# A change to a kernel

A Trainium2 kernel in Tile for eight cores. Each change is traced through the code before it is run; then its result is given, and at the end why.

## The inputs

From the reference program:

~~~python
kernel_name = 'mk_xattn_ffn_d1_seqx_r2_0ca223'
~~~

The reference program's inputs, by name, type and shape, before any split over the cores:

~~~text
x: bfloat16 [4, 1024, 1024]
ctx_1024: bfloat16 [4, 1024, 512]
L0_xattn_in_proj_w: bfloat16 [1024, 512]
L0_xattn_conv_w: bfloat16 [1024, 4]
L0_xattn_conv_b: bfloat16 [1024]
L0_xattn_x_proj_w: bfloat16 [64, 1024]
L0_xattn_dt_proj_w: bfloat16 [1024, 32]
L0_xattn_dt_proj_b: bfloat16 [1024]
L0_xattn_A_log: bfloat16 [1024, 16]
L0_xattn_D: bfloat16 [1024]
L0_ffn_W_base: bfloat16 [1024, 1024]
L0_ffn_b_base: bfloat16 [1024]
L0_ffn_W_router: bfloat16 [8, 1024]
L0_ffn_A_w: bfloat16 [8, 8, 1024]
L0_ffn_B_w: bfloat16 [8, 1024, 8]
~~~

## The kernel

This version passes the check below.

~~~python
from contextlib import ExitStack
from concourse import mybir, bass
from concourse.libnrt import PhysicalAddress, get_dma_mask_from_physical, logical_to_physical_core_id
AF = mybir.ActivationFunctionType
ALU = mybir.AluOpType
ET = mybir.EngineType
bf = mybir.dt.bfloat16
f32 = mybir.dt.float32
CHUNKS = [512, 256, 256]
STARTS = [0, 512, 768]
L = 1024
P = 128
def input_shard_spec():
    b = ("core_a", "core_b")
    return {
        "x": (b, None, None),
        "ctx_1024": (b, None, None),
        "L0_xattn_in_proj_w": ("hbm", None),
        "L0_xattn_conv_w": ("hbm", None),
        "L0_xattn_conv_b": ("hbm",),
        "L0_xattn_x_proj_w": (None, "hbm"),
        "L0_xattn_dt_proj_w": ("hbm", None),
        "L0_xattn_dt_proj_b": ("hbm",),
        "L0_xattn_A_log": ("hbm", None),
        "L0_xattn_D": ("hbm",),
    }
def kernel(tc, ins, outs):
    with ExitStack() as ctx:
        _body(ctx, tc, ins, outs)
def _body(ctx, tc, ins, outs):
    nc = tc.nc
    out = outs[0]
    x = ins["x"]
    NCH = len(CHUNKS)
    TM = max(CHUNKS)
    pid = nc.sync.partition_id()
    pid2 = nc.partition_id(engines={ET.SP, ET.Pool})
    hs = nc.sync.snap(pid % 2)
    hn = nc.sync.snap(1 - hs)
    hp_ = nc.tensor.snap(nc.tensor.partition_id() % 2)
    cst = ctx.enter_context(tc.sbuf_pool(name="cst", bufs=1))
    pa = ctx.enter_context(tc.sbuf_pool(name="pa", bufs=4))
    ph = ctx.enter_context(tc.sbuf_pool(name="ph", bufs=6))
    pc = ctx.enter_context(tc.sbuf_pool(name="pc", bufs=1))
    pw = ctx.enter_context(tc.sbuf_pool(name="pw", bufs=1))
    p2 = ctx.enter_context(tc.sbuf_pool(name="p2", bufs=2))
    psd = ctx.enter_context(tc.psum_pool(name="psd", bufs=2))
    psy = ctx.enter_context(tc.psum_pool(name="psy", bufs=2))
    psm = ctx.enter_context(tc.psum_pool(name="psm", bufs=2))
    def mm(out, lhsT, rhs, start, stop):
        nc.tensor.matmul(out, lhsT=lhsT, rhs=rhs, start=start, stop=stop, skip_group_check=True)
    wz = ph.tile([P, 512], bf, name="wz", tag="h")
    nc.vector.memset(wz[:], 0.0)
    wact = cst.tile([P, 2], f32, name="wact")
    nc.vector.memset(wact[:], 0.0)
    def pe_warm(n):
        wp = psm.tile([P, 512], f32, name="wp", tag="m")
        for _ in range(n):
            mm(wp[:], wz[:, 0:P], wz[:], True, True)
    def act_table(func):
        nc.scalar.activation(out=wact[:, 1:2], in_=wact[:, 0:1], func=func)
    ident = cst.tile([P, P], bf, name="ident")
    nc.gpsimd.memset(ident[:], 1.0)
    nc.gpsimd.affine_select(out=ident[:], in_=ident[:], pattern=[[1, P]], compare_op=ALU.is_equal,
                            fill=0.0, base=0, channel_multiplier=-1)
    ones = cst.tile([P, P], bf, name="ones")
    nc.vector.memset(ones[:], 1.0 / 1024.0)
    mhalf = cst.tile([P, 1], f32, name="mhalf")
    nc.vector.memset(mhalf[:], -0.5)
    al16 = cst.tile([P, 4, 16], bf, name="al16")
    nc.scalar.dma_start(out=al16[:], in_=ins["L0_xattn_A_log"][:, :].rearrange("(j p) n -> p j n", p=P))
    ipn = ph.tile([P, 4, 512], bf, name="ipn", tag="h")
    nc.sync.dma_start(out=ipn[:], in_=ins["L0_xattn_in_proj_w"][:, :].rearrange("(j p) d -> p j d", p=P))
    ctxn = [ph.tile([P, 4, 512], bf, name=f"ctxn{g}", tag="h") for g in range(2)]
    def ctx_load(g, n=1):
        nc.sync.dma_start(out=ctxn[g // 2][:, (g % 2) * 2:(g % 2) * 2 + 2 * n, :],
                          in_=ins["ctx_1024"][0, g * 256:(g + n) * 256, :].rearrange("(j p) d -> p j d", p=P))
    ctx_load(0)
    cw16 = cst.tile([P, 4, 4], bf, name="cw16")
    nc.sync.dma_start(out=cw16[:], in_=ins["L0_xattn_conv_w"][:, :].rearrange("(j p) k -> p j k", p=P))
    ctx_load(1)
    cb16 = cst.tile([P, 4], bf, name="cb16")
    nc.sync.dma_start(out=cb16[:], in_=ins["L0_xattn_conv_b"][:].rearrange("(j p) -> p j", p=P))
    xpn = p2.tile([64, 512], bf, name="xpn", tag="ot")
    nc.sync.dma_start(out=xpn[:], in_=ins["L0_xattn_x_proj_w"][:, :])
    dtn = cst.tile([P, 4, 32], bf, name="dtn")
    nc.sync.dma_start(out=dtn[:], in_=ins["L0_xattn_dt_proj_w"][:, :].rearrange("(j p) r -> p j r", p=P))
    db16 = cst.tile([P, 4], bf, name="db16")
    nc.sync.dma_start(out=db16[:], in_=ins["L0_xattn_dt_proj_b"][:].rearrange("(j p) -> p j", p=P))
    D16 = cst.tile([P, 4], bf, name="D16")
    nc.sync.dma_start(out=D16[:], in_=ins["L0_xattn_D"][:].rearrange("(j p) -> p j", p=P))
    ctx_load(2, 2)
    sz = cst.tile([P, 4, L], bf, name="sz")
    for j in range(4):
        nc.sync.dma_start(out=sz[:, j, :], in_=x[0, bass.ds(hs * 512 + j * P, P), :])
    ZR = P * 2048
    ZMAP = [0, 0, 0, 0, 0, 1, 2, 3]
    zer = ph.tile([P, 2048], bf, name="zer", tag="h")
    nc.gpsimd.memset(zer[:], 0.0)
    zreg = [nc.dram_tensor(f"zt{i}", [ZR + 2048], bf) for i in range(4)]
    zts = [zreg[k] for k in ZMAP]
    cds = nc.dram_tensor("cds", [16, L], bf)
    def zfill(i):
        nc.sync.dma_start(out=zreg[i][0:ZR].rearrange("(p f) -> p f", p=P), in_=zer[:])
    xnat = cst.tile([P, 4, 1024], bf, name="xnat")
    blk = 0
    blkof = {}
    for c in range(NCH):
        nb = CHUNKS[c] // 256
        for k in range(nb):
            blkof[(c, k)] = blk
            blk += 1
    def xnat_load(c, k):
        r0 = STARTS[c] + k * 128
        rows = bass.ds(hs * (CHUNKS[c] // 2) + r0, 128)
        b = blkof[(c, k)]
        nc.sync.dma_start(out=xnat[:, b, 0:512], in_=x[0, rows, bass.ds(hs * 512, 512)])
        nc.sync.dma_start(out=xnat[:, b, 512:1024], in_=x[0, rows, bass.ds(hn * 512, 512)])
    cbf = cst.tile([P, 4], f32, name="cbf")
    dbf = cst.tile([P, 4], f32, name="dbf")
    def casts():
        nc.vector.tensor_copy(out=cbf[:], in_=cb16[:])
        nc.vector.tensor_copy(out=dbf[:], in_=db16[:])
    Af = cst.tile([P, 4, 16], f32, name="Af")
    def a_prep():
        nc.scalar.activation(out=Af[:], in_=al16[:], func=AF.Exp)
        nc.vector.tensor_scalar(out=Af[:], in0=Af[:], scalar1=-1.0, scalar2=None, op0=ALU.mult)
    def evac(eng, out, in_):
        if eng == "A":
            nc.scalar.activation(out=out, in_=in_, func=AF.Copy)
        else:
            nc.vector.tensor_copy(out=out, in_=in_)
    cdg = cst.tile([P, 16, P], bf, name="cdg")
    nc.gpsimd.affine_select(out=cdg[:], in_=cw16[:].rearrange("p j k -> p (j k)").unsqueeze(2).to_broadcast([P, 16, P]),
                            pattern=[[0, 16], [1, P]], compare_op=ALU.is_equal, fill=0.0, base=0, channel_multiplier=-1)
    Ddg = cst.tile([P, 4, P], bf, name="Ddg")
    nc.gpsimd.affine_select(out=Ddg[:], in_=D16[:].unsqueeze(2).to_broadcast([P, 4, P]),
                            pattern=[[0, 4], [1, P]], compare_op=ALU.is_equal, fill=0.0, base=0, channel_multiplier=-1)
    ipT = cst.tile([P, 4, 512], bf, name="ipT")
    def ip_tr():
        pt = psd.tile([P, 4, 512], bf, name="pti", tag="db")
        for dk in range(4):
            for j in range(4):
                nc.tensor.transpose(pt[:, dk, j * P:(j + 1) * P], ipn[:, j, dk * P:(dk + 1) * P], ident[:])
        evac("D", ipT[:, 0:2, :], pt[:, 0:2, :])
        evac("A", ipT[:, 2:4, :], pt[:, 2:4, :])
    ctxT = pw.tile([P, 4, L], bf, name="ctxT", tag="wt")
    def ctx_tr(g, e0, e1):
        for d2 in range(2):
            pt = psm.tile([P, 2, 2, P], bf, name="pt2", tag="m")
            for d in range(2):
                dk = d2 * 2 + d
                for j in range(2):
                    nc.tensor.transpose(pt[:, d, j, :], ctxn[g // 2][:, (g % 2) * 2 + j, dk * P:(dk + 1) * P], ident[:])
            evac(e1 if d2 else e0, ctxT[:, d2 * 2:d2 * 2 + 2, g * 256:(g + 1) * 256], pt[:].rearrange("p d j t -> p d (j t)"))
    xpT = cst.tile([P, 4, 64], bf, name="xpT")
    dtT = cst.tile([32, 512], bf, name="dtT")
    def small_tr():
        pt = psm.tile([P, 4, 64], bf, name="pt3", tag="m")
        for j in range(4):
            nc.tensor.transpose(pt[:, j, :], xpn[:, j * P:(j + 1) * P], ident[0:64, 0:64])
        evac("D", xpT[:], pt[:])
        pt = psm.tile([32, 512], bf, name="pt4", tag="m")
        for j in range(4):
            nc.tensor.transpose(pt[:, j * P:(j + 1) * P], dtn[:, j, :], ident[:])
        evac("D", dtT[:], pt[:])
    zst = cst.tile([P, 4, 2, 6], f32, name="zst")
    zmv = cst.tile([P, 4, 2], f32, name="zmv")
    zrs = cst.tile([P, 4], f32, name="zrs")
    znb = cst.tile([P, 4], f32, name="znb")
    def z_stats(js):
        for j in js:
            for k in range(2):
                nc.vector.bn_stats(out=zst[:, j, k, :], in_=sz[:, j, k * 512:(k + 1) * 512])
            nc.vector.bn_aggr(out=zmv[:, j, :], in_=zst[:, j, :, :])
    def z_fin():
        nc.vector.tensor_scalar(out=zrs[:], in0=zmv[:, :, 1], scalar1=1e-5, scalar2=None, op0=ALU.add)
        nc.gpsimd.tensor_tensor(out=zrs[:], in0=zrs[:], in1=mhalf[:, 0:1].to_broadcast([P, 4]), op=ALU.pow)
    def z_fin2():
        nc.vector.scalar_tensor_tensor(out=znb[:], in0=zmv[:, :, 0], scalar=-1.0, in1=zrs[:], op0=ALU.mult, op1=ALU.mult)
    def z_silu(js):
        for j in js:
            nc.scalar.activation(out=sz[:, j, :], in_=sz[:, j, :], func=AF.Silu, scale=zrs[:, j:j + 1], bias=znb[:, j:j + 1])
    xdr = cst.tile([64, L], bf, name="xdr")
    ya = [cst.tile([P, 4, CHUNKS[c] // 2], bf, name=f"ya{c}") for c in range(NCH)]
    gat = nc.dram_tensor("gat", [4, L, 1024], bf)
    WTH = {}
    def wt_alloc():
        WTH["w"] = WT = pw.tile([P, 8, 1097], bf, name="WT", tag="wt")
        nc.gpsimd.memset(WT[:, :, 1096:1097], -1.0 / 1024.0)
    Bw = cst.tile([66, 1024], bf, name="Bw")
    CSb = cst.tile([P, 72], f32, name="CSb")
    nsend = 2 * sum(c // 256 for c in CHUNKS)
    cc = ctx.enter_context(tc.collective(
        replica_groups=[list(range(8))],
        shared_outs=[xdr[:], gat[:, :, :]] + [t[:] for t in ya], sems=3 + 2 * NCH + 2))
    sem_x = cc.sems[0:3]
    sem_y = cc.sems[3:3 + NCH]
    sem_o = cc.sems[3 + NCH:]
    def dest(arm, peer):
        me = arm.logical % 8
        dphys = logical_to_physical_core_id(arm.logical - me + peer, arm.node_id_4 & 1, trn_type="TRN2")
        dpa = PhysicalAddress.from_phys(dphys)
        return dict(pid=dpa.pnc, routing_id=dpa.rid, dma_engine_mask=get_dma_mask_from_physical(arm.pa.phys, dphys))
    S = [dict() for _ in range(NCH)]
    u = cst.tile([P, 4, L], bf, name="u")
    dl = cst.tile([P, 4, L], bf, name="dl")
    xT = cst.tile([P, 8, 512], bf, name="xT")
    XI, XD, DU, DG = {}, {}, {}, {}
    def fe_alloc(g):
        XI[g] = xin = ph.tile([P, 4, 515], bf, name="xin", tag="h")
        if g == 0:
            nc.gpsimd.memset(xin[:, :, 0:3], 0.0)
        else:
            nc.gpsimd.tensor_copy(out=xin[:, :, 0:3], in_=halo[:])
    HL = cst.tile([P, 4, 16], bf, name="HL")
    halo = cst.tile([P, 4, 3], bf, name="halo")
    def fe_in(g, o, N, ets, engs):
        c0 = g * 512
        for et in ets:
            pi = psm.tile([P, N], f32, name="pi", tag="m")
            for dk in range(4):
                mm(pi[:], ipT[:, dk, et * P:(et + 1) * P], ctxT[:, dk, c0 + o:c0 + o + N], dk == 0, dk == 3)
            evac(engs[et % 2], XI[g][:, et, 3 + o:3 + o + N], pi[:])
    def fe_in0(hf, pool, tag, engs):
        o = hf * 256
        tiles = [pool.tile([P, 2, 256], f32, name="pi0", tag=tag) for _ in range(2)]
        for q in range(2):
            for e in range(2):
                et = q * 2 + e
                for dk in range(4):
                    mm(tiles[q][:, e, :], ipT[:, dk, et * P:(et + 1) * P], ctxT[:, dk, o:o + 256], dk == 0 and e == 0, False)
            evac(engs[q], XI[0][:, q * 2:q * 2 + 2, 3 + o:259 + o], tiles[q][:])
    def fe_conv0(hf, pool, tag):
        o = hf * 256
        tiles = [pool.tile([P, 2, 256], f32, name="pv0", tag=tag) for _ in range(2)]
        for et in range(4):
            pv = tiles[et // 2]
            for k in range(4):
                mm(pv[:, et % 2, :], cdg[:, et * 4 + k, :], XI[0][:, et, o + k:o + k + 256], k == 0 and et % 2 == 0, False)
        for et in range(4):
            nc.scalar.activation(out=u[:, et, o:o + 256], in_=tiles[et // 2][:, et % 2, :], func=AF.Silu, bias=cbf[:, et:et + 1])
    def fe_dt0(hf, pool, tag):
        o = hf * 256
        tiles = [pool.tile([P, 2, 256], f32, name="pd0", tag=tag) for _ in range(2)]
        for et in range(4):
            pd = tiles[et // 2][:, et % 2, :]
            mm(pd, dtT[:, et * P:(et + 1) * P], XD[0][0:32, o:o + 256], et % 2 == 0, False)
            mm(pd, dtT[:, et * P:(et + 1) * P], xdr[0:32, o:o + 256], False, False)
        for et in range(4):
            nc.scalar.activation(out=dl[:, et, o:o + 256], in_=tiles[et // 2][:, et % 2, :], func=AF.Softplus, bias=dbf[:, et:et + 1])
    def fe_halo():
        nc.gpsimd.tensor_copy(out=halo[:], in_=XI[0][:, :, 512:515])
    def fe_conv(g, o, N, ets):
        c0 = g * 512 + o
        for et in ets:
            pv = psm.tile([P, N], f32, name="pv", tag="m")
            for k in range(4):
                mm(pv[:], cdg[:, et * 4 + k, :], XI[g][:, et, o + k:o + k + N], k == 0, k == 3)
            nc.scalar.activation(out=u[:, et, c0:c0 + N], in_=pv[:], func=AF.Silu, bias=cbf[:, et:et + 1])
    def fe_xd(g, o, N):
        c0 = g * 512 + o
        px = psm.tile([64, N], f32, name="px", tag="m")
        for et in range(4):
            mm(px[:], xpT[:, et, :], u[:, et, c0:c0 + N], et == 0, et == 3)
        if g not in XD:
            XD[g] = p2.tile([64, 512], bf, name="xd", tag="xd", bufs=1)
        evac("D" if g == 0 else "A", XD[g][:, o:o + N], px[:])
    def fe_send(g, o, N, si):
        c0 = g * 512 + o
        for arm in tc.SwitchCoreId([ET.Pool], n=256):
            me = arm.logical % 8
            cc.remote_dma(xdr[:, c0:c0 + N], XD[g][:, o:o + N], remote_sem=sem_x[si], **dest(arm, me ^ 1))
    def fe_recv(g, o, N, si):
        c0 = g * 512 + o
        cc.wait_inc(sem_x[si], 16, acquire=[xdr[:, c0:c0 + N]])
    def fe_bsum(g):
        c0 = g * 512
        XD["bc"] = bc = p2.tile([64, 512], bf, name="bc", tag="bc", bufs=1)
        nc.vector.tensor_tensor(out=bc[32:64, :], in0=XD[g][32:64, :], in1=xdr[32:64, c0:c0 + 512], op=ALU.add)
    def fe_cst(g):
        c0 = g * 512
        nc.sync.dma_start(out=cds[:, c0:c0 + 512], in_=XD["bc"][48:64, :])
    def fe_c(cs):
        for c in cs:
            T, cc0 = CHUNKS[c], STARTS[c]
            S[c]["Cb"] = Cb = pc.tile([P, 16, T], bf, name="Cb", tag=["Cb0", "Cb1", "Cb0"][c])
            q = 2048 // T
            for n in range(0, 16, q):
                nc.sync.dma_start(out=Cb[:, n:n + q, :], in_=cds[n:n + q, cc0:cc0 + T].unsqueeze(0).to_broadcast([P, q, T]))
    def fe_bdma(js):
        bc = XD["bc"]
        for j in js:
            dst = zts[j][0:P * 2049].rearrange("(p f) -> p f", f=2049)[:, 0:2048].rearrange("p (n t) -> n p t", t=P)[:, :, 0]
            nc.sync.dma_start(out=dst, in_=bc[32:48, (j % 4) * P:(j % 4 + 1) * P])
    def fe_bload(js):
        for j in js:
            DG[j] = dg = pc.tile([P, 2048], bf, name="dg", tag=f"dg{j % 6}")
            nc.sync.dma_start(out=dg[:], in_=zts[j][0:ZR].rearrange("(p f) -> p f", p=P))
    def fe_bt(hf):
        pb = psm.tile([P, 2, 64], f32, name="pb", tag="m")
        for j in range(2):
            o = (hf * 2 + j) * P
            mm(pb[:, j, :], XD[0][:, o:o + P], ident[0:64, 0:64], j == 0, False)
            mm(pb[:, j, :], xdr[:, o:o + P], ident[0:64, 0:64], False, True)
        XD["BT", hf] = BT = p2.tile([P, 2, 16], bf, name="BT", tag="BT")
        nc.vector.tensor_copy(out=BT[:], in_=pb[:, :, 32:48])
        for j in range(2):
            DG[hf * 2 + j] = pc.tile([P, 2048], bf, name="dg", tag=f"dg{hf * 2 + j}")
    def fe_bsel(hf, n, w):
        BT = XD["BT", hf]
        for j in range(2):
            nc.gpsimd.affine_select(out=DG[hf * 2 + j][:, n * P:(n + w) * P].rearrange("p (n t) -> p n t", t=P),
                                    in_=BT[:, j, n:n + w].unsqueeze(2).to_broadcast([P, w, P]),
                                    pattern=[[0, w], [1, P]], compare_op=ALU.is_equal, fill=0.0, base=0, channel_multiplier=-1)
    def fe_dt(g, o, N):
        c0 = g * 512 + o
        for et in range(4):
            pd = psm.tile([P, N], f32, name="pd", tag="m")
            mm(pd[:], dtT[:, et * P:(et + 1) * P], XD[g][0:32, o:o + N], True, False)
            mm(pd[:], dtT[:, et * P:(et + 1) * P], xdr[0:32, c0:c0 + N], False, True)
            nc.scalar.activation(out=dl[:, et, c0:c0 + N], in_=pd[:], func=AF.Softplus, bias=dbf[:, et:et + 1])
    def fe_du(g, o, N):
        c0 = g * 512 + o
        if g not in DU:
            DU[g] = ph.tile([P, 4, 512], bf, name="du", tag="h")
        for et in range(4):
            nc.vector.tensor_tensor(out=DU[g][:, et, o:o + N], in0=dl[:, et, c0:c0 + N], in1=u[:, et, c0:c0 + N], op=ALU.mult)
    def fe_xT(g, j0, eng):
        pt = psm.tile([P, 2, 512], bf, name="ptx", tag="m")
        for j in range(2):
            for et in range(4):
                nc.tensor.transpose(pt[:, j, et * P:(et + 1) * P], DU[g][:, et, (j0 + j) * P:(j0 + j + 1) * P], ident[:])
        evac(eng, xT[:, g * 4 + j0:g * 4 + j0 + 2, :], pt[:])
    def fe_ac(c):
        if c > 0:
            c0 = STARTS[c]
            S[c]["ac"] = ac = p2.tile([P, 4, 16], f32, name="ac", tag="ac")
            nc.vector.tensor_tensor(out=ac[:], in0=Af[:], in1=dl[:, :, c0:c0 + 1].to_broadcast([P, 4, 16]), op=ALU.mult)
            nc.scalar.activation(out=ac[:], in_=ac[:], func=AF.Exp)
    def sc_alloc(c):
        S[c]["yg"] = pw.tile([P, 2, 4, CHUNKS[c] // 2], bf, name="yg", tag=f"yg{c}")
    PIECES = []
    for c in range(NCH):
        nn = 2048 // CHUNKS[c]
        for et in range(4):
            for n0 in range(0, 16, nn):
                PIECES.append((c, et, n0, nn))
    NP = len(PIECES)
    AT, HT, HP, PY = {}, {}, {}, {}
    def p_clear(i):
        if i >= NP:
            return
        c, et, n0, nn = PIECES[i]
        AT[i] = pa.tile([P, nn, CHUNKS[c]], f32, name="a", tag="a")
        nc.gpsimd.memset(AT[i][:, :, 0:1], 0.0)
    def p_exp(i):
        if i >= NP:
            return
        c, et, n0, nn = PIECES[i]
        T = CHUNKS[c]
        for n in range(nn):
            nc.scalar.activation(out=AT[i][:, n, 1:T], in_=dl[:, et, STARTS[c] + 1:STARTS[c] + T], func=AF.Exp, scale=Af[:, et, n0 + n:n0 + n + 1])
    def hp_tile(c, et):
        if (c, et) not in HP:
            HP[(c, et)] = p2.tile([P, 16], bf, name="hp", tag="hp", bufs=6)
        return HP[(c, et)]
    def p_carry(i):
        c, et, n0, nn = PIECES[i]
        if c == NCH - 1:
            return
        T = CHUNKS[c]
        if i >= HL_FROM:
            hp = hp_tile(c + 1, et)
            nc.vector.tensor_tensor(out=hp[:, n0:n0 + nn].unsqueeze(2), in0=S[c + 1]["ac"][:, et, n0:n0 + nn].unsqueeze(2),
                                    in1=HT[i][:, :, T - 1:T], op=ALU.mult)
        else:
            nc.vector.tensor_copy(out=HL[:, et, n0:n0 + nn].unsqueeze(2), in_=HT[i][:, :, T - 1:T])
    def p_late_carry():
        for et in range((HL_FROM + 3) // 4):
            n1 = min(16, (HL_FROM - et * 4) * 4)
            hp = hp_tile(1, et)
            nc.vector.tensor_tensor(out=hp[:, 0:n1], in0=S[1]["ac"][:, et, 0:n1], in1=HL[:, et, 0:n1], op=ALU.mult)
    def p_scan(i, hf):
        c, et, n0, nn = PIECES[i]
        T = CHUNKS[c]
        nb, hn_, per = T // P, nn // 2, 512 // T
        if hf == 0:
            HT[i] = ph.tile([P, nn, T], bf, name="h", tag="h")
        db = psd.tile([P, hn_, T], f32, name="db", tag="db")
        for b in range(2):
            nA = n0 + hf * hn_ + b * per
            for j in range(nb):
                mm(db[:, b * per:(b + 1) * per, j * P:(j + 1) * P], xT[:, STARTS[c] // P + j, et * P:(et + 1) * P],
                   DG[STARTS[c] // P + j][:, nA * P:(nA + per) * P], j == 0, False)
            if c > 0:
                mm(db[:, b * per:(b + 1) * per, 0:1], ident[:], HP[(c, et)][:, nA:nA + per].unsqueeze(2), False, True)
        nc.vector.tensor_tensor_scan(
            out=HT[i][:, hf * hn_:(hf + 1) * hn_, :].rearrange("p n t -> p (n t)"),
            data0=AT[i][:, hf * hn_:(hf + 1) * hn_, :].rearrange("p n t -> p (n t)"),
            data1=db[:].rearrange("p n t -> p (n t)"), initial=0.0, op0=ALU.mult, op1=ALU.add)
    def p_mul(i):
        c, et, n0, nn = PIECES[i]
        T = CHUNKS[c]
        h = HT[i]
        eng = nc.vector if i in DVE_MUL else nc.gpsimd
        eng.tensor_tensor(out=h[:], in0=h[:], in1=S[c]["Cb"][:, n0:n0 + nn, :], op=ALU.mult)
    def p_sum(i):
        if not 0 <= i < NP:
            return
        c, et, n0, nn = PIECES[i]
        T = CHUNKS[c]
        if n0 == 0:
            PY[(c, et)] = py = psy.tile([P, T], f32, name="py", tag="y")
            mm(py[:], Ddg[:, et, :], u[:, et, STARTS[c]:STARTS[c] + T], True, False)
        py = PY[(c, et)]
        for n in range(nn):
            mm(py[:], ident[:], HT[i][:, n, :], False, n0 + n == 15)
    def p_gate(i):
        if not 0 <= i < NP:
            return
        c, et, n0, nn = PIECES[i]
        T, c0 = CHUNKS[c], STARTS[c]
        if n0 + nn == 16:
            nc.vector.tensor_tensor(out=S[c]["yg"][:, :, et, :], in0=PY[(c, et)][:].rearrange("p (a t) -> p a t", a=2),
                                    in1=sz[:, et, c0:c0 + T].rearrange("p (a t) -> p a t", a=2), op=ALU.mult)
    def ysl(c, i, t0, t1):
        if i < 4:
            return S[c]["yg"][:, bass.ds(hp_, 1), i, t0:t1].rearrange("p a t -> p (a t)")
        return ya[c][:, i - 4, t0:t1]
    def y_send(c):
        yg = S[c]["yg"]
        for arm in tc.SwitchCoreId([ET.Pool], n=256):
            me = arm.logical % 8
            cc.remote_dma(ya[c][:], yg[:, 1 - me % 2, :, :], remote_sem=sem_y[c], **dest(arm, me ^ 1))
    WS = {}
    def w_load(half):
        hv0 = hs if half == 0 else hn
        WS[half] = wn = pc.tile([P, 4, 1024], bf, name="wn", tag="Cb1")
        for j2 in range(2):
            r = bass.ds(hv0 * 512 + j2 * 256, 256)
            for q, hv in ((0, hs), (1, hn)):
                nc.sync.dma_start(out=wn[:, j2 * 2:j2 * 2 + 2, q * 512:(q + 1) * 512],
                                  in_=ins["L0_ffn_W_base"][r, bass.ds(hv * 512, 512)].rearrange("(j p) d -> p j d", p=P))
    def w_tr(jp):
        WT = WTH["w"]
        wn = WS[jp // 2]
        j0 = (jp % 2) * 2
        for k2 in range(2):
            pt = psm.tile([P, 4, 256], bf, name="ptw", tag="m")
            for k in range(4):
                for j in range(2):
                    nc.tensor.transpose(pt[:, k, j * P:(j + 1) * P], wn[:, j0 + j, (k2 * 4 + k) * P:(k2 * 4 + k + 1) * P], ident[:])
            evac("A", WT[:, k2 * 4:k2 * 4 + 4, jp * 256:(jp + 1) * 256], pt[:])
    def wr_load():
        WS["ran"] = ran = pc.tile([72, 1024], bf, name="ran", tag="dg4")
        for q, hv in ((0, hs), (1, hn)):
            nc.sync.dma_start(out=ran[0:8, q * 512:(q + 1) * 512], in_=ins["L0_ffn_W_router"][:, bass.ds(hv * 512, 512)])
            nc.sync.dma_start(out=ran[8:72, q * 512:(q + 1) * 512],
                              in_=ins["L0_ffn_A_w"][:, :, bass.ds(hv * 512, 512)].rearrange("e r d -> (e r) d"))
        WS["bwn"] = bwn = pc.tile([P, 8, 8, 8], bf, name="bwn", tag="dg5")
        for e in range(8):
            for q, hv in ((0, hs), (1, hn)):
                nc.sync.dma_start(out=bwn[:, q * 4:(q + 1) * 4, e, :],
                                  in_=ins["L0_ffn_B_w"][e, bass.ds(hv * 512, 512), :].rearrange("(j p) r -> p j r", p=P))
        for q, hv in ((0, hs), (1, hn)):
            nc.sync.dma_start(out=Bw[64:65, q * 512:(q + 1) * 512], in_=ins["L0_ffn_b_base"][bass.ds(hv * 512, 512)].unsqueeze(0))
    def wr_tr():
        WT = WTH["w"]
        ran, bwn = WS["ran"], WS["bwn"]
        pt = psm.tile([P, 8, 72], bf, name="ptr", tag="m")
        for k in range(8):
            nc.tensor.transpose(pt[:, k, :], ran[:, k * P:(k + 1) * P], ident[0:72, 0:72])
        evac("A", WT[:, :, 1024:1096], pt[:])
        pt = psm.tile([64, 8, P], bf, name="ptb", tag="m")
        for ob in range(8):
            nc.tensor.transpose(pt[:, ob, :], bwn[:, ob, :, :].rearrange("p e r -> p (e r)"), ident[:])
        nc.scalar.activation(out=Bw[0:64, :], in_=pt[:].rearrange("p a b -> p (a b)"), func=AF.Copy, scale=2.0)
    def w_cs():
        WT = WTH["w"]
        cs = p2.tile([1, 1024], bf, name="cs", tag="ot")
        for g in range(2):
            pcs = psm.tile([P, 512], f32, name="pcs", tag="m")
            for k in range(8):
                mm(pcs[:], ones[:], WT[:, k, g * 512:(g + 1) * 512], k == 0, k == 7)
            nc.scalar.activation(out=cs[:, g * 512:(g + 1) * 512], in_=pcs[0:1, :], func=AF.Copy, scale=1024.0)
        nc.sync.dma_start(out=Bw[65:66, :], in_=cs[:])
        pcs = psm.tile([P, 72], f32, name="pcs2", tag="m")
        for k in range(8):
            mm(pcs[:], ones[:], WT[:, k, 1024:1096], k == 0, k == 7)
        nc.scalar.activation(out=CSb[:], in_=pcs[:], func=AF.Copy, scale=1024.0)
    F = {}
    def ffn_x2(c, k, sqe="A"):
        b = blkof[(c, k)]
        f = F[(c, k)] = {}
        if k == 0:
            cc.wait_inc(sem_y[c], 16, acquire=[ya[c][:]])
        f["x2"] = x2 = p2.tile([P, 8, P], bf, name="x2", tag="x2", bufs=1)
        f["sq"] = sq = p2.tile([P, 8, P], bf, name="sq", tag="sq", bufs=1)
        for g in range(2):
            pp = psm.tile([P, 4, P], f32, name="pp", tag="m")
            for i in range(4):
                mm(pp[:, i, :], xnat[:, b, (g * 4 + i) * P:(g * 4 + i + 1) * P], ident[:], i == 0, False)
            for i in range(4):
                mm(pp[:, i, :], ident[:], ysl(c, g * 4 + i, k * P, (k + 1) * P), False, i == 3)
            evac("A", x2[:, g * 4:(g + 1) * 4, :], pp[:])
            if sqe == "A":
                nc.scalar.activation(out=sq[:, g * 4:(g + 1) * 4, :], in_=pp[:], func=AF.Square)
            else:
                nc.vector.tensor_tensor(out=sq[:, g * 4:(g + 1) * 4, :], in0=x2[:, g * 4:(g + 1) * 4, :], in1=x2[:, g * 4:(g + 1) * 4, :], op=ALU.mult)
    def ffn_pr(c, k):
        WT = WTH["w"]
        f = F[(c, k)]
        x2, sq = f["x2"], f["sq"]
        pr = psm.tile([P, 74], f32, name="pr", tag="m")
        for i in range(8):
            mm(pr[:, 0:73], x2[:, i, :], WT[:, i, 1024:1097], i == 0, False)
        for i in range(8):
            mm(pr[:, 73:74], sq[:, i, :], ones[:, 0:1], False, i == 7)
        ra = p2.tile([P, 74], f32, name="ra", tag="ra")
        nc.vector.tensor_copy(out=ra[:], in_=pr[:])
        nm = ra[:, 72:73]
        va = p2.tile([P, 2], f32, name="va", tag="va")
        nc.vector.scalar_tensor_tensor(out=va[:, 0:1], in0=nm, scalar=nm, in1=ra[:, 73:74], op0=ALU.mult, op1=ALU.subtract)
        nc.vector.tensor_scalar(out=va[:, 0:1], in0=va[:, 0:1], scalar1=0.0, scalar2=-1.0, op0=ALU.min, op1=ALU.mult)
        nc.vector.tensor_scalar(out=va[:, 0:1], in0=va[:, 0:1], scalar1=1e-5, scalar2=None, op0=ALU.add)
        lc = p2.tile([P, 72], f32, name="lc", tag="lc")
        nc.vector.scalar_tensor_tensor(out=lc[:], in0=CSb[:], scalar=nm, in1=ra[:, 0:72], op0=ALU.mult, op1=ALU.add)
        m8 = p2.tile([P, 8], f32, name="m8", tag="m8")
        nc.vector.max(out=m8[:], in_=lc[:, 0:8])
        gw = p2.tile([P, 8], f32, name="gw", tag="gw")
        nc.vector.tensor_scalar(out=gw[:], in0=lc[:, 0:8], scalar1=m8[:, 0:1], scalar2=None, op0=ALU.subtract)
        f["gw"], f["m8"], f["lc"], f["rs"], f["nm"], f["va"] = gw, m8, lc, va[:, 1:2], nm, va
    def ffn_rs(c, k):
        f = F[(c, k)]
        nc.gpsimd.tensor_tensor(out=f["rs"], in0=f["va"][:, 0:1], in1=mhalf[:], op=ALU.pow)
    def ffn_exp(c, k):
        f = F[(c, k)]
        nc.scalar.activation(out=f["gw"][:], in_=f["gw"][:], func=AF.Exp, scale=f["rs"])
    def ffn_g(c, k, g):
        WT = WTH["w"]
        f = F[(c, k)]
        if g == 0:
            f["t1"] = p2.tile([P, 1024], bf, name="t1", tag="t1", bufs=1)
        po = psm.tile([P, 512], f32, name="po", tag="m")
        for i in range(8):
            mm(po[:], f["x2"][:, i, :], WT[:, i, g * 512:(g + 1) * 512], i == 0, i == 7)
        nc.scalar.activation(out=f["t1"][:, g * 512:(g + 1) * 512], in_=po[:], func=AF.Copy, scale=f["rs"])
    def ffn_gate(c, k):
        f = F[(c, k)]
        gw, m8, lc, rs, nm = f["gw"], f["m8"], f["lc"], f["rs"], f["nm"]
        gs = p2.tile([P, 1], f32, name="gs", tag="gs")
        nc.vector.scalar_tensor_tensor(out=gw[:], in0=lc[:, 0:8], scalar=m8[:, 1:2], in1=gw[:], op0=ALU.is_ge, op1=ALU.mult, accum_out=gs[:])
        nc.vector.reciprocal(out=gs[:], in_=gs[:])
        nc.vector.tensor_tensor(out=gs[:], in0=gs[:], in1=rs, op=ALU.mult)
        f["hg"] = hg = p2.tile([P, 66], bf, name="hg", tag="hg")
        nc.vector.memset(hg[:, 64:65], 1.0)
        nc.vector.tensor_tensor(out=hg[:, 65:66], in0=nm, in1=rs, op=ALU.mult)
        nc.vector.scalar_tensor_tensor(out=hg[:, 0:64].rearrange("p (e r) -> p e r", r=8), in0=lc[:, 8:72].rearrange("p (e r) -> p e r", r=8),
                                       scalar=gs[:, 0:1], in1=gw[:].unsqueeze(2).to_broadcast([P, 8, 8]), op0=ALU.mult, op1=ALU.mult)
    def ffn_aug(c, k):
        f = F[(c, k)]
        pg = psm.tile([66, P], bf, name="pg", tag="m")
        nc.tensor.transpose(pg[:], f["hg"][:], ident[:])
        f["aug"] = aug = p2.tile([66, P], bf, name="aug", tag="aug")
        evac("A", aug[:], pg[:])
    def ffn_out(c, k, eng, halves=(0, 1)):
        f = F[(c, k)]
        b = blkof[(c, k)]
        if 0 in halves:
            f["ot"] = p2.tile([P, 1024], bf, name="ot", tag="ot")
        ot = f["ot"]
        for g in halves:
            po = psm.tile([P, 512], f32, name="po2", tag="m")
            mm(po[:], ident[:], xnat[:, b, g * 512:(g + 1) * 512], True, False)
            for i in range(4):
                mm(po[:, i * P:(i + 1) * P], ysl(c, g * 4 + i, k * P, (k + 1) * P), ident[:], False, False)
            if eng == "A":
                mm(po[:], ident[:], f["t1"][:, g * 512:(g + 1) * 512], False, False)
            mm(po[:], f["aug"][:], Bw[:, g * 512:(g + 1) * 512], False, True)
            if eng == "A":
                evac("A", ot[:, g * 512:(g + 1) * 512], po[:])
            else:
                nc.vector.tensor_tensor(out=ot[:, g * 512:(g + 1) * 512], in0=po[:], in1=f["t1"][:, g * 512:(g + 1) * 512], op=ALU.add)
    def ffn_tail(c, k):
        WT = WTH["w"]
        b = blkof[(c, k)]
        ffn_pr(c, k)
        f = F[(c, k)]
        ffn_rs(c, k)
        pog = psd.tile([P, 2, 512], f32, name="pog", tag="db")
        por = psd.tile([P, 2, 512], f32, name="por", tag="db")
        for g in range(2):
            mm(por[:, g, :], ident[:], xnat[:, b, g * 512:(g + 1) * 512], True, False)
            for i in range(4):
                mm(por[:, g, i * P:(i + 1) * P], ysl(c, g * 4 + i, k * P, (k + 1) * P), ident[:], False, False)
        for i in range(8):
            mm(pog[:, 0, :], f["x2"][:, i, :], WT[:, i, 0:512], i == 0, i == 7)
        for i in range(4):
            mm(pog[:, 1, :], f["x2"][:, i, :], WT[:, i, 512:1024], i == 0, False)
        ffn_exp(c, k)
        ffn_gate(c, k)
        ffn_aug(c, k)
        for g in range(2):
            mm(por[:, g, :], f["aug"][:], Bw[:, g * 512:(g + 1) * 512], False, True)
        for i in range(4, 8):
            mm(pog[:, 1, :], f["x2"][:, i, :], WT[:, i, 512:1024], False, i == 7)
        t1 = p2.tile([P, 1024], bf, name="t1", tag="t1", bufs=1)
        f["ot"] = ot = p2.tile([P, 1024], bf, name="ot", tag="ot")
        for g in range(2):
            nc.scalar.activation(out=t1[:, g * 512:(g + 1) * 512], in_=pog[:, g, :], func=AF.Copy, scale=f["rs"])
            nc.vector.tensor_tensor(out=ot[:, g * 512:(g + 1) * 512], in0=por[:, g, :], in1=t1[:, g * 512:(g + 1) * 512], op=ALU.add)
            o_send(c, k, [g], 3 + g)
    def o_send(c, k, halves=(0, 1), si=None):
        Tt = CHUNKS[c] // 2
        for arm in tc.SwitchCoreId([ET.Pool], n=256):
            me = arm.logical % 8
            bb, hh = me // 2, me % 2
            r0 = STARTS[c] + hh * Tt + k * P
            for q in halves:
                col = (q ^ hh) * 512
                cc.remote_dma(gat[bb, r0:r0 + P, col:col + 512], F[(c, k)]["ot"][:, q * 512:(q + 1) * 512],
                              remote_sem=sem_o[blkof[(c, k)] if si is None else si], **dest(arm, 0))
    def store(c, k):
        Tt, c0 = CHUNKS[c] // 2, STARTS[c]
        with tc.If(pid2 == 0):
            ge = gat[:, c0:c0 + 2 * Tt, :].rearrange("b (h t) d -> b h t d", h=2)[:, :, k * P:(k + 1) * P, :]
            oe = out[:, c0:c0 + 2 * Tt, :].rearrange("b (h t) d -> b h t d", h=2)[:, :, k * P:(k + 1) * P, :]
            cc.wait_inc(sem_o[blkof[(c, k)]], 2 * (4 * 16 + 4 * 8), acquire=[gat[:, c0 + h * Tt + k * P:c0 + h * Tt + (k + 1) * P, :] for h in range(2)])
            for h in range(2):
                nc.sync.dma_start(out=oe[:, h], in_=ge[:, h])
    def store_half(c, g, si):
        Tt, c0 = CHUNKS[c] // 2, STARTS[c]
        with tc.If(pid2 == 0):
            r = [(slice(c0 + h * Tt, c0 + (h + 1) * Tt), slice((g ^ h) * 512, (g ^ h) * 512 + 512)) for h in range(2)]
            cc.wait_inc(sem_o[si], 4 * 16 + 4 * 8, acquire=[gat[:, a, b] for a, b in r])
            for a, b in r:
                nc.sync.dma_start(out=out[:, a, b], in_=gat[:, a, b])
    DVE_MUL = {NP - 1}
    LAG = 3
    def ffn_steps(hk, s0, c, k):
        for d, fs in [(0, [lambda: ffn_x2(c, k)]),
                      (1, [lambda: ffn_pr(c, k), lambda: ffn_rs(c, k)]),
                      (2, [lambda: ffn_g(c, k, 0), lambda: ffn_exp(c, k)]),
                      (3, [lambda: ffn_g(c, k, 1), lambda: ffn_gate(c, k)]),
                      (4, [lambda: ffn_aug(c, k)]),
                      (5, [lambda: ffn_out(c, k, "A")]),
                      (6, [lambda: o_send(c, k)])]:
            hk.setdefault(s0 + d, []).extend(fs)
    AD = "AD"
    HL_FROM = 13
    hooks = {
        0: [lambda: fe_alloc(1), lambda: fe_in(1, 0, 512, [0], "AA"), lambda: zfill(0), lambda: zfill(1), lambda: z_fin()],
        1: [lambda: fe_in(1, 0, 512, [1], "AA"), lambda: zfill(2), lambda: zfill(3), lambda: w_load(0), lambda: z_fin2()],
        2: [lambda: fe_in(1, 0, 512, [2], "AA")],
        3: [lambda: fe_in(1, 0, 512, [3], "AA"), lambda: wt_alloc(), lambda: xnat_load(0, 0)],
        4: [lambda: fe_conv(1, 0, 512, [0, 1, 2, 3]), lambda: z_silu([0, 1, 2, 3]), lambda: fe_xd(1, 0, 512)],
        5: [lambda: fe_send(1, 0, 512, 2), lambda: wr_load(), lambda: xnat_load(0, 1)],
        6: [lambda: w_tr(0)],
        7: [lambda: fe_recv(1, 0, 512, 2), lambda: w_tr(1), lambda: fe_bsum(1), lambda: fe_bdma([4, 5, 6, 7]), lambda: fe_cst(1)],
        8: [lambda: w_load(1)],
        9: [lambda: fe_dt(1, 0, 512)],
        10: [lambda: fe_du(1, 0, 512)],
        11: [lambda: fe_xT(1, 0, "A"), lambda: fe_xT(1, 2, "A"), lambda: fe_ac(1), lambda: fe_ac(2)],
        12: [lambda: w_tr(2), lambda: p_late_carry()],
        13: [lambda: w_tr(3)],
        14: [lambda: wr_tr(), lambda: fe_bload([4, 5]), lambda: fe_c([1])],
        16: [lambda: w_cs()],
        15: [lambda: sc_alloc(1)],
        18: [lambda: y_send(0), lambda: fe_bload([6, 7]), lambda: fe_c([2])],
        19: [lambda: xnat_load(1, 0), lambda: xnat_load(2, 0)],
        23: [lambda: sc_alloc(2)],
        26: [lambda: y_send(1)],
    }
    ffn_steps(hooks, 19, 0, 0)
    ffn_steps(hooks, 22, 0, 1)
    ffn_steps(hooks, 27, 1, 0)
    hooks.setdefault(28, []).append(lambda: store(0, 0))
    hooks.setdefault(31, []).append(lambda: store(0, 1))
    with tc.manual_schedule(engines={ET.Activation, ET.Pool, ET.DVE, ET.PE, ET.SP}):
        act_table(AF.Exp)
        pe_warm(8)
        a_prep()
        act_table(AF.Silu)
        ip_tr()
        casts()
        ctx_tr(0, "D", "A")
        fe_alloc(0)
        fe_in0(0, psd, "db", "DA")
        ctx_tr(1, "D", "A")
        fe_in0(1, psd, "db", "DA")
        fe_conv0(0, psy, "y")
        z_stats([0, 1])
        small_tr()
        z_stats([2])
        fe_conv0(1, psd, "db")
        fe_xd(0, 0, 256)
        fe_send(0, 0, 256, 0)
        fe_halo()
        act_table(AF.Softplus)
        fe_xd(0, 256, 256)
        fe_send(0, 256, 256, 1)
        for i in range(4):
            p_clear(i)
        ctx_tr(2, "D", "D")
        fe_recv(0, 0, 256, 0)
        fe_bt(0)
        fe_dt0(0, psy, "y")
        fe_recv(0, 256, 256, 1)
        fe_bt(1)
        fe_dt0(1, psd, "db")
        fe_bsel(0, 0, 8)
        fe_bsel(1, 0, 8)
        fe_bsel(0, 8, 8)
        fe_bsel(1, 8, 8)
        fe_du(0, 0, 256)
        ctx_tr(3, "D", "D")
        fe_xT(0, 0, "D")
        fe_du(0, 256, 256)
        fe_bsum(0)
        fe_xT(0, 2, "D")
        z_stats([3])
        fe_cst(0)
        fe_c([0])
        sc_alloc(0)
        p_exp(0)
        p_exp(1)
        p_exp(2)
        for i in range(NP + LAG):
            if i < NP:
                if i > 0:
                    p_clear(i + 3)
                p_scan(i, 0)
            p_sum(i - LAG)
            if i < NP:
                p_scan(i, 1)
                p_carry(i)
                p_mul(i)
            p_gate(i - LAG)
            for hk in hooks.get(i, []):
                hk()
            p_exp(i + 3)
        y_send(2)
        pe_warm(6)
        store(1, 0)
        ffn_x2(2, 0, "D")
        pe_warm(3)
        ffn_tail(2, 0)
        store_half(2, 0, 3)
        store_half(2, 1, 4)
~~~

## The check

Each version is built for the chip and then run in the instruction-level simulator with its race detector on. The run must end, and the outputs must be finite and agree with the reference within bounds. A version can fail by a data race, a semaphore race, a deadlock, NaN or inf, wrong values, a read of memory that it has not written, or a refusal by the build. The simulator fills memory that was never written with NaN and refuses most reads of bytes that still belong to an earlier tile. Tile gives a tile its slot at its first write; tiles of one tag take their slots in the order in which the code first writes them, while other ready work may be reordered; a deadlock over slots is found when the kernel is built.

## Change 1, to the kernel above

~~~diff
--- before.py
+++ after.py
@@ -138,12 +138,11 @@
                             pattern=[[0, 4], [1, P]], compare_op=ALU.is_equal, fill=0.0, base=0, channel_multiplier=-1)
     ipT = cst.tile([P, 4, 512], bf, name="ipT")
     def ip_tr():
-        pt = psd.tile([P, 4, 512], bf, name="pti", tag="db")
+        pts = [psm.tile([P, 512], bf, name="pti", tag="m") for _ in range(2)] + [psy.tile([P, 512], bf, name="pti", tag="y") for _ in range(2)]
         for dk in range(4):
             for j in range(4):
-                nc.tensor.transpose(pt[:, dk, j * P:(j + 1) * P], ipn[:, j, dk * P:(dk + 1) * P], ident[:])
-        evac("D", ipT[:, 0:2, :], pt[:, 0:2, :])
-        evac("A", ipT[:, 2:4, :], pt[:, 2:4, :])
+                nc.tensor.transpose(pts[dk][:, j * P:(j + 1) * P], ipn[:, j, dk * P:(dk + 1) * P], ident[:])
+            evac("A" if dk % 2 else "D", ipT[:, dk, :], pts[dk][:])
     ctxT = pw.tile([P, 4, L], bf, name="ctxT", tag="wt")
     def ctx_tr(g, e0, e1):
         for d2 in range(2):
@@ -405,6 +404,12 @@
         h = HT[i]
         eng = nc.vector if i in DVE_MUL else nc.gpsimd
         eng.tensor_tensor(out=h[:], in0=h[:], in1=S[c]["Cb"][:, n0:n0 + nn, :], op=ALU.mult)
+    def p_mulh(i, hf):
+        c, et, n0, nn = PIECES[i]
+        q = nn // 2
+        h = HT[i]
+        nc.vector.tensor_tensor(out=h[:, hf * q:(hf + 1) * q, :], in0=h[:, hf * q:(hf + 1) * q, :],
+                                in1=S[c]["Cb"][:, n0 + hf * q:n0 + (hf + 1) * q, :], op=ALU.mult)
     def p_sum(i):
         if not 0 <= i < NP:
             return
@@ -585,28 +590,50 @@
     def ffn_tail(c, k):
         WT = WTH["w"]
         b = blkof[(c, k)]
-        ffn_pr(c, k)
-        f = F[(c, k)]
-        ffn_rs(c, k)
+        f = F[(c, k)] = {}
+        cc.wait_inc(sem_y[c], 16, acquire=[ya[c][:]])
+        f["x2"] = x2 = p2.tile([P, 8, P], bf, name="x2", tag="x2", bufs=1)
+        f["sq"] = sq = p2.tile([P, 8, P], bf, name="sq", tag="sq", bufs=1)
+        por = psd.tile([P, 2, 512], f32, name="por", tag="db")
         pog = psd.tile([P, 2, 512], f32, name="pog", tag="db")
-        por = psd.tile([P, 2, 512], f32, name="por", tag="db")
+        pp = [psm.tile([P, 4, P], f32, name="pp", tag="m") for _ in range(2)]
+        def pp_y(g):
+            for i in range(4):
+                mm(pp[g][:, i, :], ident[:], ysl(c, g * 4 + i, k * P, (k + 1) * P), False, i == 3)
+        def por_y(g):
+            for i in range(4):
+                mm(por[:, g, i * P:(i + 1) * P], ysl(c, g * 4 + i, k * P, (k + 1) * P), ident[:], False, False)
+        for g in range(2):
+            for i in range(4):
+                mm(pp[g][:, i, :], xnat[:, b, (g * 4 + i) * P:(g * 4 + i + 1) * P], ident[:], i == 0, False)
+            if g == 0:
+                pp_y(0)
         for g in range(2):
             mm(por[:, g, :], ident[:], xnat[:, b, g * 512:(g + 1) * 512], True, False)
-            for i in range(4):
-                mm(por[:, g, i * P:(i + 1) * P], ysl(c, g * 4 + i, k * P, (k + 1) * P), ident[:], False, False)
-        for i in range(8):
-            mm(pog[:, 0, :], f["x2"][:, i, :], WT[:, i, 0:512], i == 0, i == 7)
+        por_y(0)
+        evac("A", x2[:, 0:4, :], pp[0][:])
+        nc.vector.tensor_tensor(out=sq[:, 0:4, :], in0=x2[:, 0:4, :], in1=x2[:, 0:4, :], op=ALU.mult)
         for i in range(4):
-            mm(pog[:, 1, :], f["x2"][:, i, :], WT[:, i, 512:1024], i == 0, False)
+            mm(pog[:, 0, :], x2[:, i, :], WT[:, i, 0:512], i == 0, False)
+        pp_y(1)
+        nc.vector.tensor_copy(out=x2[:, 4:8, :], in_=pp[1][:])
+        nc.scalar.activation(out=sq[:, 4:8, :], in_=pp[1][:], func=AF.Square)
+        por_y(1)
+        ffn_pr(c, k)
+        ffn_rs(c, k)
+        for i in range(4, 8):
+            mm(pog[:, 0, :], x2[:, i, :], WT[:, i, 0:512], False, i == 7)
+        for i in range(4):
+            mm(pog[:, 1, :], x2[:, i, :], WT[:, i, 512:1024], i == 0, False)
         ffn_exp(c, k)
         ffn_gate(c, k)
+        t1 = p2.tile([P, 1024], bf, name="t1", tag="t1", bufs=1)
+        f["ot"] = ot = p2.tile([P, 1024], bf, name="ot", tag="ot")
         ffn_aug(c, k)
         for g in range(2):
             mm(por[:, g, :], f["aug"][:], Bw[:, g * 512:(g + 1) * 512], False, True)
         for i in range(4, 8):
-            mm(pog[:, 1, :], f["x2"][:, i, :], WT[:, i, 512:1024], False, i == 7)
-        t1 = p2.tile([P, 1024], bf, name="t1", tag="t1", bufs=1)
-        f["ot"] = ot = p2.tile([P, 1024], bf, name="ot", tag="ot")
+            mm(pog[:, 1, :], x2[:, i, :], WT[:, i, 512:1024], False, i == 7)
         for g in range(2):
             nc.scalar.activation(out=t1[:, g * 512:(g + 1) * 512], in_=pog[:, g, :], func=AF.Copy, scale=f["rs"])
             nc.vector.tensor_tensor(out=ot[:, g * 512:(g + 1) * 512], in0=por[:, g, :], in1=t1[:, g * 512:(g + 1) * 512], op=ALU.add)
@@ -636,7 +663,7 @@
             cc.wait_inc(sem_o[si], 4 * 16 + 4 * 8, acquire=[gat[:, a, b] for a, b in r])
             for a, b in r:
                 nc.sync.dma_start(out=out[:, a, b], in_=gat[:, a, b])
-    DVE_MUL = {NP - 1}
+    DVE_MUL = set()
     LAG = 3
     def ffn_steps(hk, s0, c, k):
         for d, fs in [(0, [lambda: ffn_x2(c, k)]),
@@ -650,7 +677,7 @@
     AD = "AD"
     HL_FROM = 13
     hooks = {
-        0: [lambda: fe_alloc(1), lambda: fe_in(1, 0, 512, [0], "AA"), lambda: zfill(0), lambda: zfill(1), lambda: z_fin()],
+        0: [lambda: ctx_tr(2, "D", "A"), lambda: ctx_tr(3, "D", "A"), lambda: fe_alloc(1), lambda: fe_in(1, 0, 512, [0], "AA"), lambda: zfill(0), lambda: zfill(1), lambda: z_fin()],
         1: [lambda: fe_in(1, 0, 512, [1], "AA"), lambda: zfill(2), lambda: zfill(3), lambda: w_load(0), lambda: z_fin2()],
         2: [lambda: fe_in(1, 0, 512, [2], "AA")],
         3: [lambda: fe_in(1, 0, 512, [3], "AA"), lambda: wt_alloc(), lambda: xnat_load(0, 0)],
@@ -662,8 +689,8 @@
         9: [lambda: fe_dt(1, 0, 512)],
         10: [lambda: fe_du(1, 0, 512)],
         11: [lambda: fe_xT(1, 0, "A"), lambda: fe_xT(1, 2, "A"), lambda: fe_ac(1), lambda: fe_ac(2)],
-        12: [lambda: w_tr(2), lambda: p_late_carry()],
-        13: [lambda: w_tr(3)],
+        12: [lambda: w_tr(2)],
+        13: [lambda: w_tr(3), lambda: p_late_carry()],
         14: [lambda: wr_tr(), lambda: fe_bload([4, 5]), lambda: fe_c([1])],
         16: [lambda: w_cs()],
         15: [lambda: sc_alloc(1)],
@@ -702,19 +729,17 @@
         fe_send(0, 256, 256, 1)
         for i in range(4):
             p_clear(i)
-        ctx_tr(2, "D", "D")
         fe_recv(0, 0, 256, 0)
+        fe_dt0(0, psy, "y")
         fe_bt(0)
-        fe_dt0(0, psy, "y")
         fe_recv(0, 256, 256, 1)
+        fe_dt0(1, psd, "db")
         fe_bt(1)
-        fe_dt0(1, psd, "db")
         fe_bsel(0, 0, 8)
         fe_bsel(1, 0, 8)
         fe_bsel(0, 8, 8)
         fe_bsel(1, 8, 8)
         fe_du(0, 0, 256)
-        ctx_tr(3, "D", "D")
         fe_xT(0, 0, "D")
         fe_du(0, 256, 256)
         fe_bsum(0)
@@ -731,20 +756,22 @@
                 if i > 0:
                     p_clear(i + 3)
                 p_scan(i, 0)
+            if 0 < i < NP:
+                p_carry(i - 1)
+                p_mul(i - 1)
+            if i == NP - 1:
+                p_mulh(i, 0)
             p_sum(i - LAG)
             if i < NP:
                 p_scan(i, 1)
-                p_carry(i)
-                p_mul(i)
+            if i == NP - 1:
+                p_mulh(i, 1)
             p_gate(i - LAG)
             for hk in hooks.get(i, []):
                 hk()
             p_exp(i + 3)
         y_send(2)
-        pe_warm(6)
         store(1, 0)
-        ffn_x2(2, 0, "D")
-        pe_warm(3)
         ffn_tail(2, 0)
         store_half(2, 0, 3)
         store_half(2, 1, 4)
~~~

### Trace

1. Hunks in order.
- `ip_tr`: one psd tile becomes four 1 KiB tiles, two tag "m" and two tag "y"; `evac` runs per `dk`.
- `p_mulh`: new half multiply on DVE.
- `ffn_tail`: absorbs `ffn_x2`; touches tags m, db, x2, sq, t1, ot and `sem_y[2]`.
- `DVE_MUL` becomes empty.
- Hook 0 gains `ctx_tr(2)` and `ctx_tr(3)`; `p_late_carry` moves from hook 12 to 13.
- Prologue: both `ctx_tr` calls leave, and `fe_dt0` precedes `fe_bt`.
- Main loop: carry and multiply lag by one piece; piece 31 uses `p_mulh`.
- Tail: `pe_warm(6)`, `pe_warm(3)` and `ffn_x2(2, 0, "D")` leave.

2. `ip_tr`. Tag "m" first holds `wp` of `pe_warm(8)`, then pti0 and pti1. pti1 needs `wp`'s slot, which frees after the eight matmuls, earlier on PE. The "y" tiles are the first in psy. Each tile owns a bank, and `pts[dk][:, j * P:(j + 1) * P]` fills its 512 columns in four transposes. `ipT[:, dk, :]` is written for dk 0..3, so all four planes exist before `fe_in0`. PSUM stays 4 + 2 + 2 = 8 banks.

3. Next users of those banks: `ctx_tr(0)` waits for the evacuations of pti0 and pti1, and `fe_conv0(0, psy, "y")` for pti2 and pti3. The evacuations need only PE work that is already issued. No cycle arises.

4. Does the moved `ctx_tr` leave `ctxT[:, :, 512:1024]` unwritten before a read? Readers of that half are the `fe_in(1, ...)` calls in hooks 0 to 3. In hook 0 the list begins with both `ctx_tr` calls. `fe_in0` reads only columns 0..511. `wt_alloc` in hook 3 reuses tag "wt" and follows the last `fe_in`. That order holds.

5. Tag "h" has six slots, and two lifetimes change. `wz` now ends at `pe_warm(8)`, whereas the later warm-ups held it to the tail. `ctxn[1]` now lives to hook 0. First writes run wz, ipn, ctxn0, ctxn1, zer, xin0, du0, HT0, xin1, HT1, HT2. Up to xin1, three tiles are needed; wz, ipn, ctxn0 and (after `fe_halo`) xin0 are free. HT1 can follow ctxn1. HT2 can follow zer, whose last reads are the zfills of hook 1, on the SP queue and independent of HT2.

6. A later trip, i = 5: live tiles at `p_scan(5, 0)` are HT2, HT3, HT4, HT5, with HT2 read by `p_sum(2)` right after; xin1 ended in hook 4. At i = 10, du1 adds one to HT8..HT10, because `p_sum(7)` has gone. At i = 11, HT8 to HT11 and du1 make five, within six. In strict rotation du1 takes HT5's slot, summed at i = 8. No slot deadlock appears.

7. Lagged carry. At trip i the code issues `p_scan(i, 0)`, then `p_carry(i - 1)`, `p_mul(i - 1)`. Does `p_carry` read a state already multiplied by C? In code order it precedes the in-place `p_mul`, and Tile orders the write after the read. `p_sum(i - 3)` reads HT[i-3], whose multiply came at trip i-2. That gap of one trip suffices.

8. Carry values. `HL_FROM = 13`: pieces 0..12 go to `HL`, and `p_carry(12)` now happens at i = 13. `p_late_carry` takes `range(4)`; for et = 3, n1 = min(16, 4) = 4, exactly piece 12's columns. It is in hook 13, after `p_carry(12)`. Left in hook 12 it would have read too soon; the move settles that.

9. Pieces 13..15 write the rest of HP(1,3) at trips 14..16, and piece 22 reads it first. Piece 16 reads HP(1,0), complete at 13. For chunk 2, piece 24 reads HP(2,0) from piece 16 and piece 25 from piece 17, written at trips 17 and 18; pieces 30 and 31 need pieces 22 and 23, written at 23 and 24. `hp` has six slots: HP(2,2) at trip 21 needs HP(1,0), last read at piece 17; HP(2,3) at trip 23 needs HP(1,1), last read at piece 19. Free in time.

10. Cb lifetime: `p_mul(15)` now falls at trip 16, still before `fe_c([2])` in hook 18 reuses "Cb0". `p_mul(16)` at 17 finds Cb(1) from hook 14, and `p_mul(24)` at 25 finds Cb(2).

11. Last piece. `p_mul(30)` comes at i = 31; trips 32..34 issue no multiply. Piece 31 has c = 2, et = 3, n0 = 8, nn = 8, so q = 4: `p_mulh(31, 0)` covers h[0:4] with Cb[8:12], written by `p_scan(31, 0)`; the second half follows `p_scan(31, 1)` with Cb[12:16]. All operands are bf16 in SBUF at partition 0, which is legal on DVE. Every piece is multiplied once.

12. Pool against DVE: at trip i, `p_clear(i + 3)` needs AT[i-1] released by `p_scan(i - 1, 1)`, already issued. `p_mul(i - 1)` then waits for `p_carry(i - 1)`, behind `p_scan(i, 0)`, which needs AT[i], cleared at trip i-3. The waits point backwards. `y_send(0)` at hook 18 follows `p_gate(15)`, whose sum needs the multiply of trip 16.

13. `fe_dt0` before `fe_bt`: both follow the matching `fe_recv`, and read XD[0] and `xdr` only. `fe_bsel` still follows `fe_bt`, so BT and the DG tiles exist. Nothing overlaps.

14. `ffn_tail` data. F[(2,0)] is created here, and x2, sq are set before `ffn_pr` reads them. The receive wait is kept: `cc.wait_inc(sem_y[c], 16, acquire=[ya[c][:]])`, after `y_send(2)` and `store(1, 0)` as before. The x2 and sq halves 0:4 and 4:8 are all written before `ffn_pr`.

15. Accumulation. Each `pp` bank starts with `i == 0` and each `por[:, g, :]` with True, in its own 2 KiB bank. As the Trainium skill says on PSUM, `first_mm` clears the whole bank's bits on the quadrants the matmul writes, here all 128 partitions, so later slices of `pp` overwrite and then add, and those of `por` add. `pog[:, 0, :]` starts once and its second four matmuls add; nothing restarts that bank. Sums match the former ones.

16. `nc.vector.tensor_copy(out=x2[:, 4:8, :], in_=pp[1][:])` and the ScalarE Square both read `pp[1]`. The Trainium skill warns that even two reads by different engines in one bank and quadrant collide. Here Tile's bank tracker orders any two engines' accesses within one bank of a tensor, so the pair runs in series.

17. Slots in the tail: first writes are pp0, pp1, pr, pg. pr needs pp0, freed by the ACT evacuation; sq[0:4] reads x2 rather than PSUM. pg needs pp1, freed by Square and the copy. PE's wait on x2[0:4] before pog precedes `pp_y(1)`, and that ACT evacuation depends only on pp0. por and pog take psd after the last scans. t1 and x2 of (1,0) were last read by trips 32 and 30. `sem_o` indices 3 and 4 remain within five. No cycle.

18. Weighing: no fault was found. The riskiest access is `p_late_carry` reading piece 12's HL columns, closed by its place in hook 13 after `p_carry(i - 1)`; next is the shared read of `pp[1]`, closed by Tile's ordering. The forecast is a pass.

Verdict before the run: it passes the check (chance of passing: 88 in 100).

### Result

The version passed the check.

## Why change 1 passed

A near version read memory that it had not written, or went out of bounds:

~~~text
concourse.bass_interp.WorkerFailure: Worker process crashed during simulation: 1 (exit code 1), 2 (exit code 1), 6 (exit code 1)
Worker 1 raised RuntimeError: Attempt to read data for sbuf tensor HL_196 (id: 46) accessed memory that's uninitialized
(The other workers' errors are in this exception's `raised`, and on stderr.)
~~~

From that version to this one:

~~~diff
--- before.py
+++ after.py
@@ -690,6 +690,6 @@
         10: [lambda: fe_du(1, 0, 512)],
         11: [lambda: fe_xT(1, 0, "A"), lambda: fe_xT(1, 2, "A"), lambda: fe_ac(1), lambda: fe_ac(2)],
-        12: [lambda: w_tr(2), lambda: p_late_carry()],
-        13: [lambda: w_tr(3)],
+        12: [lambda: w_tr(2)],
+        13: [lambda: w_tr(3), lambda: p_late_carry()],
         14: [lambda: wr_tr(), lambda: fe_bload([4, 5]), lambda: fe_c([1])],
         16: [lambda: w_cs()],
~~~

The place that could break most easily is the late carry. The loop now calls `p_carry(i - 1)` under `if 0 < i < NP:`, so the carry of piece i is issued in trip i + 1. With `HL_FROM = 13`, pieces 0 to 12 store their last states in `HL`. Piece 12 has et = 3 and n0 = 0, and alone writes `HL[:, 3, 0:4]`. `p_late_carry` reads exactly those columns last: for et = 3, `n1 = min(16, (HL_FROM - et * 4) * 4)` is 4.

In the near version the hook ran at the end of trip 12, when only `p_carry(11)` had been issued. Nothing had written those four columns, and worker 1 reports a read of `HL_196` that is "uninitialized"; the errors of workers 2 and 6 are not printed. The message does not give the columns; the code leaves only these. The differing lines put `p_late_carry()` into hook 13, after trip 13 has issued `p_carry(12)`. The kernel before the change was protected by calling `p_carry(i)` in trip i, ahead of that trip's hooks.

The deciding rule comes from the check as described and from the message: a read of bytes never written can fail a version, as `p_late_carry`'s read of `HL` failed the near one. Tile orders a read after writes that the code issues earlier; it cannot supply a write issued later.

The trace in hindsight. The forecast was right. Step 8 decided it: it counted `p_carry(12)` into trip 13 and said of the hook "Left in hook 12 it would have read too soon", which the near version's run bears out.

Step 13 is false in "read XD[0] and `xdr` only": `fe_dt0` also reads `dtT` and `dbf`, and `fe_bt` also reads `ident`; all are written earlier in the code. Step 17 is false in "that ACT evacuation depends only on pp0": it also needs the single `x2` slot (`bufs=1`), which the same step finds last read in trip 30.

The pass settles, for the build and the simulator, the slot doubts of steps 5, 6 and 17. The shared reads of `pp[1]` in step 16 rest on Tile's ordering. A run on a chip: not run.

To carry over. When a loop's producer is delayed by one trip, recount the trip in which its last item is written and check that every hook reading the collected buffer comes after it. Here the boundary item, piece 12 under `HL_FROM = 13`, decides that hook 12 is too early and hook 13 is late enough.
